# A change to a kernel

A Trainium2 kernel in raw Bass. Each change is traced through the code before it is run; then its result is given, and at the end why.

## The inputs

The reference program's inputs, by name, type and shape:

~~~text
L0_attn_x: float32 [1, 2048, 512]
L0_attn_Wqk_w: float32 [128, 512]
L0_attn_Wqk_b: float32 [128]
L0_attn_Wv_w: float32 [64, 512]
L0_attn_Wv_b: float32 [64]
L0_attn_Wo_w: float32 [512, 64]
L0_attn_Wo_b: float32 [512]
L0_ffn_gate_w: float32 [8, 512]
L0_ffn_gate_b: float32 [8]
L0_ffn_expert_w: float32 [8, 512, 512]
L0_ffn_expert_b: float32 [8, 512]
L0_c: float32 [1, 512]
L0_wmod: float32 [512, 3072]
L1_attn_W_in: float32 [2048, 512]
L1_attn_conv_w: float32 [1024, 4]
L1_attn_conv_b: float32 [1024]
L1_attn_Wx: float32 [64, 1024]
L1_attn_dt_ln_w: float32 [32]
L1_attn_b_ln_w: float32 [16]
L1_attn_c_ln_w: float32 [16]
L1_attn_Wdt: float32 [1024, 32]
L1_attn_dt_bias: float32 [1024]
L1_attn_A: float32 [1024, 16]
L1_attn_D_param: float32 [1024]
L1_attn_W_out: float32 [512, 1024]
L1_ffn_up: float32 [16, 32, 128]
L1_ffn_down: float32 [16, 128, 32]
L1_ffn_perm: int32 [512]
L1_c: float32 [1, 512]
L1_wmod: float32 [512, 3072]
~~~

## The kernel

This version passes the check below. Parts that the changes do not touch are left out, as marked.

~~~python
from contextlib import ExitStack
import concourse.bass as bass
from concourse import mybir
F32 = mybir.dt.float32
BF16 = mybir.dt.bfloat16
U32 = mybir.dt.uint32
I32 = mybir.dt.int32
ALU = mybir.AluOpType
ACT = mybir.ActivationFunctionType
AX = mybir.AxisListType
P = 128
T = 2048
D = 512
KT = D // P
W = 512
NCH = T // W
# ... lines 17 to 20 left out
EXPERTS = 8
LN_EPS = 1e-5
SHIFT_A, SCALE_A, GATE_A, SHIFT_B, SCALE_B, GATE_B = range(6)
DI = 1024
DT = DI // P
NST = 16
RANK = 32
TAPS = 4
SW = 256
# ... lines 30 to 35 stand in the diff
    def sb(name, shape, dt=F32):
        return ctx.enter_context(nc.sbuf_tensor(name, shape, dt))
    return sb
def sem_alloc(ctx, nc, prefix, used=None):
    def sem(name):
        made = ctx.enter_context(nc.semaphore(prefix + "_" + name))
        if used is not None:
            used.append(made)
        return made
    return sem
class LayerNorm:
    def __init__(self, nc, ctx, prefix, consts, psum, stat_bank, x, centred, scale, shift):
        sb, sem = sb_alloc(ctx, nc), sem_alloc(ctx, nc, prefix, consts.used)
        self.nc, self.c, self.x, self.centred = nc, consts, x, centred
        self.scale, self.shift = scale, shift
# ... lines 51 to 98 left out
    def inverse(self, dve):
        dve.wait_ge(self.turn_done, 1)
        turned = self.ps_sd.rearrange("p (t i c) -> p i t c", i=NCH, c=32)
# ... lines 102 to 114 left out
    def modulate(self, act, i):
        nc = self.nc
        act.wait_ge(self.norm_done, i + 1)
        for k in range(KT):
            last = nc.scalar.activation(self.h[:, i % 2, k, :], self.centred[:, k, i * W:(i + 1) * W], ACT.Identity,
                                        bias=self.shift[:, k:k + 1], scale=self.scale[:, k:k + 1])
# ... lines 121 to 123 left out
class Modulation:
    def __init__(self, nc, ctx, layer, d, g, wmod, psum, bank):
        sb, sem = sb_alloc(ctx, nc), sem_alloc(ctx, nc, f"mod{layer}", g.used)
        self.nc, self.layer, self.d, self.g = nc, layer, d, g
# ... lines 128 to 173 left out
    def finish(self, dve):
        nc, step = self.nc, self.step
        mod = self.g.mod[:, self.layer]
        dve.wait_ge(self.col_done, 1)
        for half, n in enumerate((4, 2)):
            turned = self.ps_col[:, half].rearrange("p (k s c) -> p s k c", s=4, c=32)
            nc.vector.tensor_copy(mod[:, 4 * half:4 * half + n, :], turned[:, 0:n, :, 0]).then_inc(step, 1)
        dve.wait_ge(step, 2)
        scales, gates = mod[:, SCALE_A::3, :], mod[:, GATE_A::3, :]
# ... lines 183 to 191 left out
def qkv(nc, d, g, scratch):
    with ExitStack() as ctx:
        sb, sem = sb_alloc(ctx, nc), sem_alloc(ctx, nc, "qkv", g.used)
# ... lines 195 to 202 left out
        psum = ctx.enter_context(nc.psum_tensor("qkv_psum", [P, 8, W], F32))
# ... lines 204 to 208 left out
        weights_in = sem("weights_in")
        x_in = [sem(f"x{i}_in") for i in range(NCH)]
        qk_done, v_done = sem("qk_done"), sem("v_done")
        qk_out, v_out = sem("qk_out"), sem("v_out")
        split = sem("split")
# ... lines 214 to 216 left out
        xsrc = d["x"].rearrange("(k p) t -> p k t", p=P)
# ... lines 218 to 342 left out
def attention(nc, d, g, scratch):
# ... lines 344 to 356 left out
    with ExitStack() as ctx:
        sb, sem = sb_alloc(ctx, nc), sem_alloc(ctx, nc, "att", g.att_used)
# ... lines 359 to 371 left out
        psum = ctx.enter_context(nc.psum_tensor("att_psum", [P, 8, W], F32))
# ... lines 373 to 386 left out
        def head_steps(hh):
            q, k, at = (qst, kst, (hh - 1) * T) if hh else (g.q0, g.k0, 0)
            return q, k, [slice(at + t * P, at + (t + 1) * P) for t in range(KTILES)], [slice(at + j * W, at + (j + 1) * W) for j in range(QC)]
        @block.sync
        def _(sp):
# ... lines 392 to 394 left out
            for hh in range(1, HEADS):
                at = slice((hh - 1) * T, hh * T)
# ... lines 397 to 589 left out
def late_weights(g):
    flat = g.late[:]
    win, wout = KT * 2 * DI, DT * D
    return (flat[:, 0:win].rearrange("p (k m) -> p k m", k=KT), flat[:, win:win + wout].rearrange("p (t m) -> p t m", t=DT),
            flat[:, win + wout:])
def experts(nc, d, g, scratch):
    TT = T // P
# ... lines 597 to 604 stand in the diff
    with ExitStack() as ctx:
        sb, sem = sb_alloc(ctx, nc), sem_alloc(ctx, nc, "moe")
        wo = sb("moe_wo", [HEADS * E + 1, D])
        wos = sb("moe_wo_gated", [FILLED, D])
        wg = sb("moe_wg", [P, KT, EXPERTS])
        bg = sb("moe_bg", [P, EXPERTS])
        be = sb("moe_be", [EXPERTS, D])
# ... lines 612 to 618 stand in the diff
        starts = sb("moe_starts", [P, TT])
        tiles = sb("moe_tiles", [P, TILES])
        rows = sb("moe_rows", [P, len(ROW), D])
        att = sb("moe_att", [FILLED, T])
        rec = sb("moe_rec", [HEADS * E, T])
        turned = rec[0:EXPERTS, :]
        x = sb("moe_x", [P, TT, D])
        h = sb("moe_h", [P, TT, D])
        back = h
        ht = sb("moe_ht", [P, 2, D])
# ... lines 629 to 645 left out
        pos = sb("moe_pos", [P, TT])
        pos_int = sb("moe_pos_int", [P, TT], U32)
# ... lines 648 to 657 stand in the diff
        ps_before, ps_total = psum[:, 6, 0:TT * EXPERTS], psum[:, 7, 0:TT * EXPERTS]
        ps_turn = [psum[0:EXPERTS, b, :] for b in range(NCH)]
# ... lines 660 to 667 stand in the diff
        rows_mm, rows_out, gated, ones_set, att_ready = (sem(n) for n in ("rows_mm", "rows_out", "gated", "ones_set", "att_ready"))
        att_mm, x1_done, stat_done, var_done, sd_done, rstd_done, norm_done, scaled, centred, h_done, ht_mm, ht_out, gate_mm = (sem(n) for n in (
            "att_mm x1_done stat_done var_done sd_done rstd_done norm_done scaled centred h_done ht_mm ht_out gate_mm").split())
        pick, chosen_done, count_mm, place_step, place_done, owner_done = (sem(n) for n in (
            "pick chosen_done count_mm place_step place_done owner_done").split())
        turn_mm, turned_out, bias_mm, biased = (sem(n) for n in "turn_mm turned_out bias_mm biased".split())
        scattered, st_mm, st_out, y_mm, y_done = (sem(n) for n in "scattered st_mm st_out y_mm y_done".split())
# ... lines 675 to 690 stand in the diff
            for semaphore in g.att_used:
                sp.sem_clear(semaphore)
            sp.dma_start(rec[:], scratch.rec.unsqueeze(1).to_broadcast([HEADS, E, T])).then_inc(att_in, 16)
            sp.dma_start(wg[:], d["wg"].rearrange("(k p) m -> p k m", p=P)).then_inc(weights_in, 16)
            sp.dma_start(bg[:], d["bg"].to_broadcast([P, EXPERTS])).then_inc(weights_in, 16)
            for dst, name in CONSTS:
                sp.dma_start(dst[:], d[name]).then_inc(weights_in, 16)
            for i in range(NCH):
                if i >= 2:
                    sp.wait_ge(x_in[i % 2], 16 * (i // 2))
                sp.dma_start(x[:, i * TT // NCH:(i + 1) * TT // NCH], d["xt"][i * W:(i + 1) * W, :].rearrange("(t p) f -> p t f", p=P)).then_inc(x_in[i % 2], 16)
            for b in range(2):
                sp.wait_ge(x_in[b], 16 * NCH // 2)
            sp.wait_ge(zeros_set, 1)
            sp.dma_start(scratch.sorted_h.rearrange("(j p) f -> p j f", p=P), zeros[:].unsqueeze(1).to_broadcast([P, TILES, D])).then_inc(zeroed, 16)
# ... lines 706 to 708 left out
            for j in range(TILES):
                if j >= LOADS:
# ... lines 711 to 724 stand in the diff
            modulated = 0
            for t in range(TT):
                pool.wait_ge(norm_done, t + 1)
                if t in DVE_TILES:
                    pool.wait_ge(h_done, t)
                    pool.sem_inc(h_done, 1)
                    continue
                nc.gpsimd.tensor_tensor(h[:, t], h[:, t], rows[:, ROW[SCALE_B]], ALU.mult).then_inc(scaled, 1)
                modulated += 1
                pool.wait_ge(scaled, modulated)
                nc.gpsimd.tensor_tensor(h[:, t], h[:, t], rows[:, ROW[SHIFT_B]], ALU.add).then_inc(h_done, 1)
            pool.wait_ge(zeroed, 16)
            pool.wait_ge(place_done, 1)
            pool.wait_ge(h_done, TT)
# ... lines 739 to 743 left out
            for t in range(TT):
                if t >= BACKS:
# ... lines 746 to 762 stand in the diff
                        pe.wait_ge(att_ready, n // (TT // NCH) + 1)
# ... lines 764 to 767 left out
                if 0 <= t < TT:
                    pe.wait_ge(h_done, t + 1)
                    if t >= 2:
                        pe.wait_ge(ht_out, t - 1)
                    for k in range(KT):
                        last = nc.tensor.transpose(ps_ht[t % 2][:, k * P:(k + 1) * P], h[:, t, k * P:(k + 1) * P], g.ident[:])
# ... lines 774 to 805 left out
            for j in range(TILES):
# ... lines 807 to 812 left out
                for k in range(KT):
                    last = nc.tensor.matmul(ps_y[j % YSLOTS], ht[:, j % 2, k * P:(k + 1) * P],
# ... lines 815 to 841 stand in the diff
                    nc.scalar.activation(sd[:, n:n + 1], meanvar[:, n, 1:2], ACT.Sqrt, bias=g.ln_eps[:, 0:1]).then_inc(sd_done, 1)
                t = n - 4
                if t >= 0:
                    act.wait_ge(ht_mm, t + 1)
                    if t >= 2:
                        act.wait_ge(gate_mm, t - 1)
                    nc.scalar.copy(ht[:, t % 2], ps_ht[t % 2]).then_inc(ht_out, 1)
            for i in range(NCH):
                act.wait_ge(turn_mm, i + 1)
                nc.scalar.copy(turned[:, i * W:(i + 1) * W], ps_turn[i]).then_inc(turned_out, 1)
# ... lines 852 to 854 left out
            for j in range(TILES):
                act.wait_ge(st_mm, j + 1)
                act.wait_ge(gate_mm, TT)
                if j >= 2:
                    act.wait_ge(y_mm, j - 1)
                nc.scalar.copy(ht[:, j % 2], ps_st[j % 2]).then_inc(st_out, 1)
# ... lines 861 to 863 left out
                store(j)
# ... lines 865 to 894 stand in the diff
            for filled in (att, wos):
# ... lines 896 to 898 left out
            dve.wait_ge(weights_in, 16 * (len(CONSTS) + 2))
            dve.wait_ge(rows_out, len(ROW))
            nc.vector.tensor_tensor(wos[0:HEADS * E + 1], wo[:], rows[0:HEADS * E + 1, ROW[GATE_A]], ALU.mult).then_inc(gated, 1)
            nc.vector.tensor_tensor(bes[:], be[:], rows[0:EXPERTS, ROW[GATE_B]], ALU.mult).then_inc(gated, 1)
# ... lines 903 to 907 left out
            def residual(t):
                if t % (TT // NCH) == 0:
                    i = t // (TT // NCH)
                    dve.wait_ge(x_in[i % 2], 16 * (i // 2 + 1))
                dve.wait_ge(att_mm, t + 1)
                nc.vector.tensor_tensor(x[:, t], x[:, t], ps_a[t % A_BANKS], ALU.add).then_inc(x1_done, 1)
# ... lines 914 to 989 left out
            def add(t):
                dve.wait_ge(back_in[t % BACKS], 16 * (t // BACKS + 1))
                nc.vector.tensor_tensor(x[:, t], x[:, t], back[:, t], ALU.add).then_inc(x2_done, 1)
            def statistics2(t):
                dve.wait_ge(x2_done, t + 1)
                nc.vector.bn_stats(stat[:, t], x[:, t]).then_inc(stat2_done, 1)
            def variance2(t):
                dve.wait_ge(stat2_done, t + 1)
                nc.vector.bn_aggr(meanvar[:, t], stat[:, t]).then_inc(var2_done, 1)
            def inverse2(t):
                dve.wait_ge(sd2_done, t + 1)
# ... lines 1001 to 1007 stand in the diff
            for n in range(TT + 2):
                if 0 <= n - 2 < TT:
                    inverse2(n - 2)
                if n < TT:
                    add(n)
# ... lines 1013 to 1018 left out
def state_space(nc, d, g, scratch):
    ROWS = RANK + 2 * NST
    ST = SW // P
    GROUPS = NST // NG
    J = P // 32
# ... lines 1024 to 1026 left out
    DP = DT // 2
    MP = KT
# ... lines 1029 to 1034 left out
    with ExitStack() as ctx:
        sb, sem = sb_alloc(ctx, nc), sem_alloc(ctx, nc, "ssm")
        win, wout, spare = late_weights(g)
        conv = spare.rearrange("p (t k m) -> p t k m", t=DT, k=TAPS)
        wx = sb("ssm_wx", [P, DT, ROWS])
        wdt = sb("ssm_wdt", [RANK, DI])
# ... lines 1041 to 1044 left out
        dpar = sb("ssm_d", [P, DT])
        lnw = sb("ssm_lnw", [ROWS, 1])
# ... lines 1047 to 1058 stand in the diff
        rwide = sb("ssm_rwide", [P, ST, ROWS])
        normed = sb("ssm_normed", [ROWS, SW])
        bc = sb("ssm_bc", [P, 2, 2, GROUPS, SW])
        delta = sb("ssm_delta", [P, DT, SW])
        du = sb("ssm_du", [P, 2, SW])
        rep = sb("ssm_rep", [P, 2, 2, J, SW])
        scan = sb("ssm_scan", [P, RING, J, SW])
        state = sb("ssm_state", [P, DT, GROUPS, J])
        y = sb("ssm_y", [P, 2, DT, SW])
        psum = ctx.enter_context(nc.psum_tensor("ssm_psum", [P, 8, W], F32))
        ps_y = [psum[:, s, 0:SW] for s in (0, 1)]
# ... lines 1070 to 1088 stand in the diff
              16: ("out", 0), 17: ("out", 1), 19: ("rms", 0), 21: ("step", 0), 22: ("step", 1),
              24: ("step", 2), 25: ("step", 3), 27: ("out", 2), 28: ("out", 3)}
# ... lines 1091 to 1094 left out
        def at(c, q):
# ... lines 1096 to 1103 left out
        ORDER = list(FIRST) + [key for c in range(SCH) for q in range(UNITS) for key in at(c, q)] + [("out", SCH - 1, i) for i in range(MP)]
        PLACE = {key: n for n, key in enumerate(ORDER)}
        def bank(kind, c, i=0):
            return ps_m[PLACE[kind, c, i] % 2]
        def halves(kind, c, i):
            return bank(kind, c, i).rearrange("p (i t) -> p i t", i=2)
        U_COPY, CONV_OUT, GATE_OUT = {3: 0, 4: 1, 7: 2, 9: 3}, {6: 0, 8: 1, 10: 2, 12: 3}, {13: 0, 14: 1, 15: 2, 17: 3}
        SILU, ROWS_OUT, RMS, GATE_SILU, H_OUT = 13, 16, 18, 20, 24
        LATE_GATE, LATE_STEP, LATE_SILU, LATE_DELTA = {2: 2, 4: 3}, {3: 2, 5: 3}, 5, {3: 2, 5: 3}
        STEP_OUT = {24: 0, 25: 1, 27: 2, 28: 3}
# ... lines 1114 to 1128 stand in the diff
                    sp.wait_ge(bc_in[(c - 1) % 2], 64 * ((c - 1) // 2 + 1))
                sp.dma_start(scratch.bc, normed[RANK:ROWS, :]).then_inc(bc_stored, 16)
# ... lines 1131 to 1134 left out
                src = scratch.bc.rearrange("(s k n) t -> n s k t", s=2, n=NG)
                for n in range(NG):
                    sp.dma_start(bc[32 * n:32 * n + 32, c % 2], src[n].unsqueeze(0).to_broadcast([32, 2, GROUPS, SW])).then_inc(bc_in[c % 2], 16)
            def repeat(c, t):
# ... lines 1139 to 1150 left out
                src = scratch.drive[s % 2].rearrange("q (j i) t -> i q j t", j=J)
                for n in range(NG):
# ... lines 1153 to 1164 stand in the diff
                             (wdt, d["wdt"]), (dtb, d["dtb"]), (amat, d["a"]), (select, d["select"])):
                sp.dma_start(dst[:], src).then_inc(weights_in, 16)
# ... lines 1167 to 1170 left out
            for c in range(SCH):
                for t in range(DT):
                    if t == 1 and c >= 2:
                        store(c - 2)
                    if t == 1 and c + 2 < SCH:
                        load_x(c + 2)
                    if t == 2 and c >= 1:
                        load_residual(c - 1)
                    c2, t2 = ahead(c, t)
                    if t == DT - 2 and c + 1 < SCH:
# ... lines 1181 to 1188 stand in the diff
        def _(pool):
            nc.gpsimd.memset(state[:], 0.0).then_inc(zeroed, 1)
            nc.gpsimd.memset(halo[:], 0.0).then_inc(zeroed, 1)
            pool.wait_ge(taps_in, 16 * 2)
            for t in range(DT):
                for k in range(TAPS):
                    nc.gpsimd.tensor_scalar(conv[:, t, k, :], g.ident[:], convw[:, t, k:k + 1], 0.0, ALU.mult, ALU.add).then_inc(diag_done, 1)
            for t in range(DT):
                nc.gpsimd.tensor_scalar(skip[:, t, :], g.ident[:], dpar[:, t:t + 1], 0.0, ALU.mult, ALU.add).then_inc(diag_done, 1)
# ... lines 1198 to 1232 left out
        def _(pe):
# ... lines 1234 to 1293 left out
            def gate_project(c, pair):
                for i in range(2):
                    m = DI + (2 * pair + i) * P
                    for k in range(KT):
                        last = nc.tensor.matmul(halves("gate", c, pair)[:, i], win[:, k, m:m + P], h[:, c % 2, k, :], start=(k == 0), stop=(k == KT - 1))
                last.then_inc(gate_mm, 1)
            def output(c, m):
# ... lines 1301 to 1307 stand in the diff
                Q, s = c * UNITS + q, c * DT + t
                if gr == 0 and s >= 2:
# ... lines 1310 to 1335 left out
            for kind, c, i in FIRST:
                if (kind, i) == ("proj", 0):
                    pe.wait_ge(g.win_in[0], 16)
                if kind == "rows":
                    pe.wait_ge(weights_in, 16 * 8)
                if (kind, i) == ("gate", 0):
# ... lines 1342 to 1348 stand in the diff
                        misc(*key)
                    sum_states(c, q)
            for m in range(MP):
                misc("out", SCH - 1, m)
        @block.scalar
        def _(act):
# ... lines 1355 to 1365 stand in the diff
                act.wait_ge(proj_done, n + 1)
                if n >= 2:
                    act.wait_ge(conv_done, n - 1)
                    act.wait_ge(halo_saved, n - 1)
                nc.scalar.copy(upre[:, pair % 2, :, TAPS - 1:], halves("proj", c, pair)).then_inc(upre_out, 1)
            def copy_conv(c, pair):
                act.wait_ge(conv_done, c * DP + pair + 1)
# ... lines 1373 to 1402 left out
            def step_out(c, pair):
# ... lines 1404 to 1413 left out
                for i in range(2):
                    t = 2 * pair + i
                    nc.scalar.activation(z[:, i], z[:, i], ACT.Abs, bias=dtb[:, t:t + 1]).then_inc(abs_done, 1)
                act.wait_ge(abs_done, 2 * n + 2)
                nc.scalar.activation(z, z, ACT.Exp, scale=-1.0).then_inc(expneg_done, 1)
                act.wait_ge(expneg_done, n + 1)
                nc.scalar.activation(z, z, ACT.Ln, bias=1.0).then_inc(soft_done, 1)
            def copy_gate(c, pair):
                act.wait_ge(gate_mm, c * DP + pair + 1)
                if pair == 0 and c >= 2:
                    act.wait_ge(ygate_done, (c - 1) * DT)
                nc.scalar.copy(gate[:, c % 2, 2 * pair:2 * pair + 2, :], halves("gate", c, pair)).then_inc(gate_out, 1)
            def silu_gate(c):
# ... lines 1427 to 1432 stand in the diff
                    act.wait_ge(dve_input, dve_inputs(c * UNITS))
                nc.scalar.copy(ps_b, bc[:, c % 2, 0, 1::2, :]).then_inc(b_set, 1)
            def decays(c, q):
# ... lines 1436 to 1439 left out
                for half in range(2):
# ... lines 1441 to 1443 left out
                    for i in range(2):
                        j = 2 * half + i
                        nc.scalar.activation(ps_decay[n % HALF_BANKS][:, i], rep[:, s % 2, 0, j, :], ACT.Exp,
                                             scale=amat[:, t, gr, j:j + 1]).then_inc(decay_done, 1)
# ... lines 1448 to 1466 left out
            for c in range(SCH):
                for q in range(UNITS):
# ... lines 1469 to 1483 left out
                    if c + 2 < SCH and q == H_OUT:
# ... lines 1485 to 1488 left out
                        step_out(0, LATE_STEP[q])
                    if c == 0 and q == LATE_SILU:
# ... lines 1491 to 1499 stand in the diff
                n = c * DP + pair
                if n >= 2:
                    dve.wait_ge(conv_done, n - 1)
                if c >= 1:
                    dve.wait_ge(halo_saved, n - DP + 1)
                nc.vector.tensor_reduce(upre[:, pair % 2, :, 0:TAPS - 1], halo[:, 2 * pair:2 * pair + 2, :].unsqueeze(3), AX.X, ALU.max).then_inc(halo_in, 1)
            def save_halo(c, pair):
                n = c * DP + pair
                dve.wait_ge(upre_out, n + 1)
                dve.wait_ge(halo_in, n + 1)
# ... lines 1510 to 1530 left out
            def unit(c, q):
# ... lines 1532 to 1539 left out
                for j in range(J):
                    if j % 2 == 0:
                        dve.wait_ge(decay_done, Q * J + j + 2)
                    nc.vector.tensor_tensor_scan(scan[:, Q % RING, j, :], ps_decay[(2 * Q + j // 2) % HALF_BANKS][:, j % 2], scan[:, Q % RING, j, :],
                                                 state[:, t, gr, j:j + 1], ALU.mult, ALU.add).then_inc(scan_done, 1)
                dve.wait_ge(scan_done, (Q + 1) * J)
                nc.vector.tensor_reduce(state[:, t, gr, :], scan[:, Q % RING, :, SW - 1:SW], AX.X, ALU.max).then_inc(carry_done, 1)
            def gate_y(s):
                c, t = s // DT, s % DT
                dve.wait_ge(summed, s + 1)
                dve.wait_ge(gate_done, c + 1)
# ... lines 1551 to 1562 stand in the diff
                save_halo(0, pair)
            dve.wait_ge(weights_in, 16 * 8)
            rms_norm(0)
            for pair in range(DP - 2):
# ... lines 1567 to 1569 left out
            for c in range(SCH):
                for q in range(UNITS):
                    if c + 1 < SCH:
# ... lines 1573 to 1577 left out
                            rms_norm(c + 1)
                        if q in DELTA:
# ... lines 1580 to 1595 stand in the diff
    UPS, HIDS, YS = len(UP_BANKS), 2, len(Y_BANKS)
    with ExitStack() as ctx:
        sb, sem = sb_alloc(ctx, nc), sem_alloc(ctx, nc, "mlp")
# ... lines 1599 to 1603 left out
        bias = sb("mlp_bias", [P, QUAD, KT])
# ... lines 1605 to 1607 left out
        psum = ctx.enter_context(nc.psum_tensor("mlp_psum", [P, 8, W], F32))
# ... lines 1609 to 1612 left out
        weights_in, rows_done, up_scaled, bias_mm, bias_out = (sem(n) for n in (
            "weights_in", "rows_done", "up_scaled", "bias_mm", "bias_out"))
        x_in = [sem("x_first_in"), sem("x_rest_in")]
# ... lines 1616 to 1714 left out
def build(nc, d, out, stages=STAGES):
    scratch = Consts()
    scratch.parts = nc.dram_tensor("parts", [PARTS, 2 * HEADS * E, T], BF16).ap()
    neg = nc.dram_tensor("negmax_rows", [HEADS, 2, T // P, 4, 32], BF16).ap()
# ... lines 1719 to 1721 left out
    scratch.neg = Rows()
    scratch.num = nc.dram_tensor("att_num", [HEADS * E, T], F32).ap()
    scratch.den = nc.dram_tensor("att_den", [HEADS, T], F32).ap()
# ... lines 1725 to 1731 stand in the diff
    scratch.x3 = nc.dram_tensor("x_after_ssm", [D, T], F32).ap()
    scratch.modb = nc.dram_tensor("mod_rows", [D, 4], F32).ap()
    with ExitStack() as ctx:
        sb = sb_alloc(ctx, nc)
        g = Consts()
# ... lines 1737 to 1742 stand in the diff
        g.ones_row = sb("ones_row", [1, W])
        g.ln_eps = sb("ln_eps", [P, 1])
        g.rms_eps = sb("rms_eps", [P, 1])
        g.mod = sb("mod", [P, 2, 6, KT])
        g.perm = sb("perm", [P, KT], U32)
        g.modp = sb("mod_permuted", [P, KT, 4])
        g.perm_in, g.mod_stored, g.mod_in = (ctx.enter_context(nc.semaphore(n)) for n in ("perm_in", "mod_rows_stored", "mod_permuted_in"))
        with ExitStack() as layer0:
            g.v = layer0.enter_context(nc.sbuf_tensor("v_tokens", [P, T // P * HEADS * E], F32))
            g.q0, g.k0 = (layer0.enter_context(nc.sbuf_tensor(n, [P, T], BF16)) for n in ("q_head0", "k_head0"))
            if stages > 1:
                qkv(nc, d, g, scratch)
            if stages > 2:
# ... lines 1756 to 1761 stand in the diff
                state_space(nc, d, g, scratch)
# ... lines 1763 to 1812 left out
~~~

## The check

Each version is built for the chip and then run in the instruction-level simulator with its race detector on. The run must end, and the outputs must be finite and agree with the reference within bounds. A version can fail by a data race, a semaphore race, a deadlock, NaN or inf, wrong values, a read of memory that it has not written, or a refusal by the build. The simulator fills memory that was never written with NaN and refuses most reads of bytes that still belong to an earlier tile.

## Change 1, to the kernel above

~~~diff
--- before.py
+++ after.py
@@ -30,6 +30,7 @@
 SCH = T // SW
 NG = 4
 SLOTS = 3
+TSLOTS = 4
 RMS_EPS = 1e-6
 MH, MD, MM = 16, 32, 128
 def sb_alloc(ctx, nc):
@@ -597,8 +598,8 @@
     TILES = TT + EXPERTS - 1
     A_BANKS, LAG = 3, 7
     LOADS, YSLOTS, BACKS = 4, 3, 4
-    TSLOTS, TC = 4, SW // P
-    ACT_TILES = range(1, TT, 2)
+    TC = SW // P
+    DVE_NORMS = range(0, TT, 4)
     ROW = {w: i for i, w in enumerate((GATE_A, SCALE_B, SHIFT_B, GATE_B))}
     DVE_TILES = range(1, TT, 4)
     FILLED = 96
@@ -612,7 +613,7 @@
         bes = sb("moe_be_gated", [EXPERTS, D])
         we = g.late[:].rearrange("p (e k m) -> p e k m", e=EXPERTS, k=KT)
         win, wout, spare = late_weights(g)
-        hnt = spare.rearrange("p (s k t) -> p s k t", s=TSLOTS, k=KT)
+        hnt = g.turned[:].rearrange("p (s k t) -> p s k t", s=TSLOTS, k=KT)
         order = sb("moe_order", [P, 2, P])
         first = sb("moe_first", [P, EXPERTS, TT])
         iota = sb("moe_iota", [P, EXPERTS])
@@ -648,10 +649,10 @@
         zeros = sb("moe_zeros", [P, D])
         srt = sb("moe_sorted", [P, LOADS, D])
         y = sb("moe_y", [P, YSLOTS, D])
-        x2t = sb("moe_x2t", [P, TSLOTS, KT, SW])
+        gate_row = sb("moe_gate_row", [P, D])
         shift2 = sb("moe_shift2", [P, TT])
         psum = ctx.enter_context(nc.psum_tensor("moe_psum", [P, 8, W], F32))
-        ps_rows = [psum[:, b, :] for b in (4, 5, 6, 7)]
+        ps_rows = [psum[:, b, :] for b in (4, 5, 6, 7, 3)]
         ps_a = [psum[:, b, :] for b in range(A_BANKS)]
         ps_gate = psum[:, 3, 0:TT * EXPERTS]
         ps_ht = [psum[:, b, :] for b in (4, 5)]
@@ -660,8 +661,7 @@
         ps_bias = [psum[:, b, :] for b in (4, 5)]
         ps_st = [psum[:, b, :] for b in (0, 1)]
         ps_y = [psum[:, b, :] for b in (2, 3, 6)]
-        ps_x2 = [psum[:, b, :] for b in (4, 5, 7)]
-        ps_hn = [psum[:, b, :] for b in (0, 1, 3)]
+        ps_hn = [psum[:, b, :] for b in (4, 5, 7)]
         weights_in, att_in, experts_in, zeros_set, zeroed = (sem(n) for n in (
             "weights_in", "att_in", "experts_in", "zeros_set", "zeroed"))
         x_in = [sem("x_even_in"), sem("x_odd_in")]
@@ -675,16 +675,18 @@
         srt_in = [sem(f"sorted{i}_in") for i in range(LOADS)]
         y_stored = [sem(f"y{i}_stored") for i in range(YSLOTS)]
         back_in = [sem(f"back{i}_in") for i in range(BACKS)]
-        x2_done, x2_mm, x2_out, stat2_done, var2_done, sd2_done, rstd2_done, shift2_done, hn_dve, hn_act, hn_mm, hn_out = (sem(n) for n in (
-            "x2_done x2_mm x2_out stat2_done var2_done sd2_done rstd2_done shift2_done hn_dve hn_act hn_mm hn_out").split())
-        x2_stored, hn_stored = ([sem(f"{n}{s}_stored") for s in range(TSLOTS)] for n in ("x2t", "hnt"))
+        x2_done, wout_gated, x2_stored, stat2_done, var2_done, sd2_done, rstd2_done, shift2_done, hn_dve, hn_act, hn_mm, hn_out = (sem(n) for n in (
+            "x2_done wout_gated x2_stored stat2_done var2_done sd2_done rstd2_done shift2_done hn_dve hn_act hn_mm hn_out").split())
         block = ctx.enter_context(nc.Block())
-        xdst, hdst = (a.rearrange("(k p) t -> p k t", p=P) for a in (scratch.x2, scratch.hn))
+        xdst = scratch.x2.rearrange("(t p) f -> p t f", p=P)
+        hdst = scratch.hn.rearrange("(k p) t -> p k t", p=P)
         CONSTS = ((wo, "wo"), (be, "be"), (order, "order"), (first, "first"), (iota, "iota"), (starts, "starts"), (tiles, "tiles"))
         def normalised(t):
-            if t in ACT_TILES:
-                return hn_act, ACT_TILES.index(t) + 1
-            return hn_dve, t - len(range(1, t, 2)) + 1
+            if t in DVE_NORMS:
+                return hn_dve, DVE_NORMS.index(t) + 1
+            return hn_act, on_act(t) + 1
+        def on_act(t):
+            return t - len([s for s in DVE_NORMS if s < t])
         @block.sync
         def _(sp):
             sp.dma_start(att[0:HEADS * E, :], scratch.num).then_inc(att_in, 16)
@@ -711,14 +713,11 @@
                     sp.wait_ge(st_mm, j - LOADS + 1)
                 sp.dma_start(srt[:, j % LOADS], scratch.sorted_h[j * P:(j + 1) * P, :]).then_inc(srt_in[j % LOADS], 16)
             for i in range(SCH):
-                s, at = i % TSLOTS, slice(i * SW, (i + 1) * SW)
-                sp.wait_ge(x2_out, (i + 1) * TC)
-                sp.dma_start(xdst[:, :, at], x2t[:, s]).then_inc(x2_stored[s], 16)
+                sp.wait_ge(x2_done, (i + 1) * TC)
+                sp.dma_start(xdst[:, i * TC:(i + 1) * TC], x[:, i * TC:(i + 1) * TC]).then_inc(x2_stored, 16)
                 sp.wait_ge(hn_out, (i + 1) * TC)
-                sp.dma_start(hdst[:, :, at], hnt[:, s]).then_inc(hn_stored[s], 16)
-            for s in range(TSLOTS):
-                sp.wait_ge(x2_stored[s], 16 * SCH // TSLOTS)
-                sp.wait_ge(hn_stored[s], 16 * SCH // TSLOTS)
+                sp.dma_start(hdst[:, :, i * SW:(i + 1) * SW], hnt[:, i % TSLOTS]).then_inc(g.hn_stored[i % TSLOTS], 16)
+            sp.wait_ge(x2_stored, 16 * SCH)
         @block.gpsimd
         def _(pool):
             pool.wait_ge(rows_out, len(ROW))
@@ -746,17 +745,21 @@
                     pool.wait_ge(back_in[t % BACKS], 16 * (t // BACKS))
                 pool.indirect_dma_start(back[:, t], None, scratch.sorted_y, bass.IndirectOffsetOnAxis(ap=pos_int[:, t:t + 1], axis=0)
                                         ).then_inc(back_in[t % BACKS], 16)
+            pool.wait_ge(g.win_in[2], 16)
+            for t in range(DT):
+                nc.gpsimd.tensor_tensor(wout[:, t], wout[:, t], gate_row[:], ALU.mult).then_inc(wout_gated, 1)
+            pool.wait_ge(wout_gated, DT)
         @block.tensor
         def _(pe):
-            for i, which in enumerate(ROW):
+            for i, (layer, which) in enumerate([(0, which) for which in ROW] + [(1, GATE_A)]):
                 for k in range(KT):
-                    last = nc.tensor.matmul(ps_rows[i][:, k * P:(k + 1) * P], g.mod[:, 0, which, k:k + 1].to_broadcast([P, P]), g.ident[:],
+                    last = nc.tensor.matmul(ps_rows[i][:, k * P:(k + 1) * P], g.mod[:, layer, which, k:k + 1].to_broadcast([P, P]), g.ident[:],
                                             start=True, stop=True)
                 last.then_inc(rows_mm, 1)
             pe.wait_ge(weights_in, 16 * (len(CONSTS) + 2))
             pe.wait_ge(gated, 2)
             pe.wait_ge(ones_set, 3)
-            pe.wait_ge(rows_out, len(ROW))
+            pe.wait_ge(rows_out, len(ROW) + 1)
             for n in range(TT + LAG + 1):
                 if n < TT:
                     if n % (TT // NCH) == 0:
@@ -815,27 +818,20 @@
                                             we[:, bass.ds(expert, 1), k, :].rearrange("p o m -> p (o m)"), start=(k == 0), stop=(k == KT - 1))
                 last.then_inc(y_mm, 1)
             pe.wait_ge(y_done, TILES)
-            for n in range(TT + 2):
-                if n < TT:
-                    pe.wait_ge(x2_done, n + 1)
-                    if n >= len(ps_x2):
-                        pe.wait_ge(x2_out, n - len(ps_x2) + 1)
-                    for k in range(KT):
-                        last = nc.tensor.transpose(ps_x2[n % len(ps_x2)][:, k * P:(k + 1) * P], x[:, n, k * P:(k + 1) * P], g.ident[:])
-                    last.then_inc(x2_mm, 1)
-                t = n - 2
-                if t >= 0:
-                    pe.wait_ge(*normalised(t))
-                    if t >= len(ps_hn):
-                        pe.wait_ge(hn_out, t - len(ps_hn) + 1)
-                    for k in range(KT):
-                        last = nc.tensor.transpose(ps_hn[t % len(ps_hn)][:, k * P:(k + 1) * P], back[:, t, k * P:(k + 1) * P], g.ident[:])
-                    last.then_inc(hn_mm, 1)
+            for t in range(TT):
+                pe.wait_ge(*normalised(t))
+                if t >= len(ps_hn):
+                    pe.wait_ge(hn_out, t - len(ps_hn) + 1)
+                for k in range(KT):
+                    last = nc.tensor.transpose(ps_hn[t % len(ps_hn)][:, k * P:(k + 1) * P], back[:, t, k * P:(k + 1) * P], g.ident[:])
+                last.then_inc(hn_mm, 1)
         @block.scalar
         def _(act):
             for i in range(len(ROW)):
                 act.wait_ge(rows_mm, i + 1)
                 nc.scalar.copy(rows[:, i], ps_rows[i]).then_inc(rows_out, 1)
+            act.wait_ge(rows_mm, len(ROW) + 1)
+            nc.scalar.copy(gate_row[:], ps_rows[len(ROW)]).then_inc(rows_out, 1)
             for n in range(TT + 4):
                 if n < TT:
                     act.wait_ge(var_done, n + 1)
@@ -865,30 +861,28 @@
             act.wait_ge(y_mm, TILES)
             wsrc = d["win"].rearrange("(k p) m -> p k m", p=P)
             act.dma_start(win[:, :, 0:DI], wsrc[:, :, 0:DI]).then_inc(g.win_in[0], 16)
-            act.dma_start(win[:, :, DI:], wsrc[:, :, DI:]).then_inc(g.win_in[1], 16)
             act.dma_start(wout, d["wout"].rearrange("(k p) m -> p k m", p=P)).then_inc(g.win_in[2], 16)
             def deviation2(t):
                 act.wait_ge(var2_done, t + 1)
                 nc.scalar.activation(sd[:, t:t + 1], meanvar[:, t, 1:2], ACT.Sqrt, bias=g.ln_eps[:, 0:1]).then_inc(sd2_done, 1)
             def normalise2(t):
-                act.wait_ge(shift2_done, ACT_TILES.index(t) + 1)
+                act.wait_ge(shift2_done, on_act(t) + 1)
                 nc.scalar.activation(back[:, t], x[:, t], ACT.Identity, bias=shift2[:, t:t + 1], scale=rstd[:, t:t + 1]).then_inc(hn_act, 1)
-            def put(src, dst, stored, t):
+            def turn_out(t):
                 c, at = t // TC, t % TC * P
+                act.wait_ge(hn_mm, t + 1)
                 if c >= TSLOTS and t % TC == 0:
-                    act.wait_ge(stored[c % TSLOTS], 16 * (c // TSLOTS))
-                return nc.scalar.copy(dst[:, c % TSLOTS, :, at:at + P], src.rearrange("p (k t) -> p k t", k=KT))
+                    act.wait_ge(g.hn_stored[c % TSLOTS], 16 * (c // TSLOTS))
+                nc.scalar.copy(hnt[:, c % TSLOTS, :, at:at + P], ps_hn[t % len(ps_hn)].rearrange("p (k t) -> p k t", k=KT)).then_inc(hn_out, 1)
             for n in range(TT + 4):
+                if n == TT // 2:
+                    act.dma_start(win[:, :, DI:], wsrc[:, :, DI:]).then_inc(g.win_in[1], 16)
                 if 0 <= n - 1 < TT:
                     deviation2(n - 1)
-                if n - 2 in ACT_TILES:
+                if 0 <= n - 2 < TT and n - 2 not in DVE_NORMS:
                     normalise2(n - 2)
-                if 0 <= n - 1 < TT:
-                    act.wait_ge(x2_mm, n)
-                    put(ps_x2[(n - 1) % len(ps_x2)], x2t, x2_stored, n - 1).then_inc(x2_out, 1)
                 if n - 4 >= 0:
-                    act.wait_ge(hn_mm, n - 3)
-                    put(ps_hn[(n - 4) % len(ps_hn)], hnt, hn_stored, n - 4).then_inc(hn_out, 1)
+                    turn_out(n - 4)
         @block.vector
         def _(dve):
             nc.vector.memset(zeros[:], 0.0).then_inc(zeros_set, 1)
@@ -1001,7 +995,7 @@
                 nc.vector.reciprocal(rstd[:, t:t + 1], sd[:, t:t + 1]).then_inc(rstd2_done, 1)
             def normalise2(t):
                 dve.wait_ge(rstd2_done, t + 1)
-                if t in ACT_TILES:
+                if t not in DVE_NORMS:
                     nc.vector.scalar_tensor_tensor(shift2[:, t:t + 1], meanvar[:, t, 0:1], -1.0, rstd[:, t:t + 1], ALU.mult, ALU.mult).then_inc(shift2_done, 1)
                 else:
                     nc.vector.tensor_scalar(back[:, t], x[:, t], meanvar[:, t, 0:1], rstd[:, t:t + 1], ALU.subtract, ALU.mult).then_inc(hn_dve, 1)
@@ -1047,12 +1041,12 @@
         group = sb("ssm_group", [ROWS, 3])
         select = sb("ssm_select", [P, 32])
         skip = sb("ssm_skip", [P, DT, P])
-        x = sb("ssm_x", [P, KT, SW])
-        xres = sb("ssm_xres", [P, KT, SW])
         h = sb("ssm_h", [P, 2, KT, SW])
+        xres = sb("ssm_xres", [P, ST, D])
+        xout = sb("ssm_xout", [P, KT, SW])
         halo = sb("ssm_halo", [P, DT, TAPS - 1])
         upre = sb("ssm_upre", [P, 2, 2, SW + TAPS - 1])
-        u = sb("ssm_u", [P, 2, DT, SW])
+        u = g.turned[:].rearrange("p (b t s) -> p b t s", b=2, t=DT)
         gate = sb("ssm_gate", [P, 2, DT, SW])
         proj = sb("ssm_proj", [ROWS, SW])
         rms = sb("ssm_rms", [P, ST, 3])
@@ -1070,19 +1064,21 @@
         ps_m = [psum[:, s, :] for s in (2, 3)]
         ps_b = psum[:, 4, :].rearrange("p (g t) -> p g t", g=DVE_GROUPS)
         ps_decay = [psum[:, s, :].rearrange("p (j t) -> p j t", j=2) for s in (5, 6, 7)]
-        scale, shift, gates = g.mod[:, 1, SCALE_A], g.mod[:, 1, SHIFT_A], g.mod[:, 1, GATE_A]
-        (weights_in, taps_in, diag_done, zeroed, x_in, h_done, halo_in, halo_saved, proj_done, upre_out, conv_done, conv_out, u_done, wx_done, proj_out, stat_done, rlog_done,
+        scale, shift = g.mod[:, 1, SCALE_A], g.mod[:, 1, SHIFT_A]
+        (weights_in, taps_in, diag_done, zeroed, h_done, halo_in, halo_saved, proj_done, upre_out, conv_done, conv_out, u_done, wx_done, proj_out, stat_done, rlog_done,
          rwide_done, rb_done, normed_done, bc_stored, b_set, wdt_done, abs_done, expneg_done, soft_done, relu_done,
          delta_done, du_done, drive_stored, decay_done, dve_input, pool_input, scan_done, carry_done, read_done, sum_done, summed,
          gate_mm, gate_out, gate_done, ygate_done, out_mm, x3_done, x3_stored, xres_in) = (sem(n) for n in (
-             "weights_in taps_in diag_done zeroed x_in h_done halo_in halo_saved proj_done upre_out conv_done conv_out u_done wx_done proj_out stat_done rlog_done "
+             "weights_in taps_in diag_done zeroed h_done halo_in halo_saved proj_done upre_out conv_done conv_out u_done wx_done proj_out stat_done rlog_done "
              "rwide_done rb_done normed_done bc_stored b_set wdt_done abs_done expneg_done soft_done relu_done "
              "delta_done du_done drive_stored decay_done dve_input pool_input scan_done carry_done read_done sum_done summed "
              "gate_mm gate_out gate_done ygate_done out_mm x3_done x3_stored xres_in").split())
         rep_in = [sem("rep_even_in"), sem("rep_odd_in")]
+        x_in = [sem("x_even_in"), sem("x_odd_in")]
         bc_in = [sem("bc_even_in"), sem("bc_odd_in")]
         block = ctx.enter_context(nc.Block())
-        xsrc, hsrc = (a.rearrange("(k p) t -> p k t", p=P) for a in (scratch.x2, scratch.hn))
+        xsrc = scratch.x2.rearrange("(t p) f -> p t f", p=P)
+        hsrc = scratch.hn.rearrange("(k p) t -> p k t", p=P)
         xdst = scratch.x3.rearrange("(k p) t -> p k t", p=P)
         AT = {0: ("proj", 0), 1: ("proj", 1), 3: ("conv", 0), 4: ("proj", 2), 5: ("conv", 1), 6: ("proj", 3), 7: ("conv", 2),
               9: ("conv", 3), 10: ("gate", 0), 11: ("gate", 1), 12: ("gate", 2), 13: ("rows", 0), 14: ("gate", 3), 15: ("square", 0),
@@ -1114,15 +1110,16 @@
         CARRY_HALO, SAVE_HALO = {1: 0, 2: 1, 6: 2, 8: 3}, {4: 0, 5: 1, 8: 2, 10: 3}
         NORMED = 21
         DELTA = {24: 0, 25: 1, 27: 2, 28: 3}
-        RESIDUAL = {19: 0, 20: 1, 30: 2, 31: 3}
+        OUT_COPY = {19: 0, 20: 1, 30: 2, 31: 3}
         GATE_Y, DRIVE = 2, 1
         def ahead(c, t):
             return (c, t + 2) if t + 2 < DT else (c + 1, t + 2 - DT)
         @block.sync
         def _(sp):
             def load_x(c):
-                sp.wait_ge(h_done, c)
-                sp.dma_start(x[:], hsrc[:, :, c * SW:(c + 1) * SW]).then_inc(x_in, 16)
+                if c >= 2:
+                    sp.wait_ge(gate_mm, (c - 1) * DP)
+                sp.dma_start(h[:, c % 2], hsrc[:, :, c * SW:(c + 1) * SW]).then_inc(x_in[c % 2], 16)
             def bc_rows(c):
                 sp.wait_ge(normed_done, c + 1)
                 if c >= 1:
@@ -1153,12 +1150,15 @@
                     sp.dma_start(rep[32 * n:32 * n + 32, s % 2], src).then_inc(rep_in[s % 2], 16)
             def load_residual(c):
                 if c >= 1:
-                    sp.wait_ge(x3_stored, 16 * c)
-                sp.dma_start(xres[:], xsrc[:, :, c * SW:(c + 1) * SW]).then_inc(xres_in, 16)
+                    sp.wait_ge(out_mm, c * MP)
+                sp.dma_start(xres[:], xsrc[:, c * ST:(c + 1) * ST, :]).then_inc(xres_in, 16)
             def store(c):
                 sp.wait_ge(x3_done, (c + 1) * KT)
-                sp.dma_start(xdst[:, :, c * SW:(c + 1) * SW], xres[:]).then_inc(x3_stored, 16)
+                sp.dma_start(xdst[:, :, c * SW:(c + 1) * SW], xout[:]).then_inc(x3_stored, 16)
+            sp.wait_ge(g.hn_stored[0], 16 * SCH // TSLOTS)
             load_x(0)
+            for s in range(1, TSLOTS):
+                sp.wait_ge(g.hn_stored[s], 16 * SCH // TSLOTS)
             for dst, src in ((convw, d["convw"]), (dpar, d["d"])):
                 sp.dma_start(dst[:], src).then_inc(taps_in, 16)
             for dst, src in ((convb, d["convb"]), (wx, d["wx"].rearrange("(k p) m -> p k m", p=P)), (group, d["group"]), (lnw, d["lnw"]),
@@ -1181,8 +1181,8 @@
                         bc_rows(c + 1)
                     if c2 < SCH:
                         repeat(c2, t2)
+            load_residual(SCH - 1)
             store(SCH - 2)
-            load_residual(SCH - 1)
             store(SCH - 1)
             sp.wait_ge(x3_stored, 16 * SCH)
         @block.gpsimd
@@ -1301,7 +1301,11 @@
                 if m == 0:
                     pe.wait_ge(ygate_done, (c + 1) * DT)
                 for t in range(DT):
-                    last = nc.tensor.matmul(bank("out", c, m)[:, 0:SW], wout[:, t, m * P:(m + 1) * P], y[:, c % 2, t, :], start=(t == 0), stop=(t == DT - 1))
+                    nc.tensor.matmul(bank("out", c, m)[:, 0:SW], wout[:, t, m * P:(m + 1) * P], y[:, c % 2, t, :], start=(t == 0), stop=False)
+                if m == 0:
+                    pe.wait_ge(xres_in, 16 * (c + 1))
+                for s in range(ST):
+                    last = nc.tensor.matmul(bank("out", c, m)[:, s * P:(s + 1) * P], xres[:, s, m * P:(m + 1) * P], g.ident[:], start=False, stop=(s == ST - 1))
                 last.then_inc(out_mm, 1)
             def sum_states(c, q):
                 t, gr = q // GROUPS, q % GROUPS
@@ -1342,7 +1346,6 @@
                     pe.wait_ge(g.win_in[1], 16)
                 misc(kind, c, i)
             pe.wait_ge(diag_done, DT * (TAPS + 1))
-            pe.wait_ge(g.win_in[2], 16)
             for c in range(SCH):
                 for q in range(UNITS):
                     for key in at(c, q):
@@ -1355,11 +1358,9 @@
             def exp_and_log():
                 nc.scalar.preload_act_table_set("natural_log_exp_and_others")
             def modulate(c):
-                act.wait_ge(x_in, 16 * (c + 1))
-                if c >= 2:
-                    act.wait_ge(gate_mm, (c - 1) * DP)
+                act.wait_ge(x_in[c % 2], 16 * (c // 2 + 1))
                 for k in range(KT):
-                    last = nc.scalar.activation(h[:, c % 2, k, :], x[:, k, :], ACT.Identity, bias=shift[:, k:k + 1], scale=scale[:, k:k + 1])
+                    last = nc.scalar.activation(h[:, c % 2, k, :], h[:, c % 2, k, :], ACT.Identity, bias=shift[:, k:k + 1], scale=scale[:, k:k + 1])
                 last.then_inc(h_done, 1)
             def copy_u(c, pair):
                 n = c * DP + pair
@@ -1427,6 +1428,11 @@
                 act.wait_ge(gate_out, (c + 1) * DP)
                 nc.scalar.activation(gate[:, c % 2], gate[:, c % 2], ACT.Silu).then_inc(gate_done, 1)
                 exp_and_log()
+            def copy_out(c, m):
+                act.wait_ge(out_mm, c * KT + m + 1)
+                if m == 0 and c >= 1:
+                    act.wait_ge(x3_stored, 16 * c)
+                nc.scalar.copy(xout[:, m, :], bank("out", c, m)[:, 0:SW]).then_inc(x3_done, 1)
             def set_b(c):
                 act.wait_ge(bc_in[c % 2], 64 * (c // 2 + 1))
                 if c >= 1:
@@ -1491,9 +1497,13 @@
                         silu_gate(0)
                     if c + 1 < SCH and q in STEP_OUT:
                         step_out(c + 1, STEP_OUT[q])
+                    if c >= 1 and q in OUT_COPY:
+                        copy_out(c - 1, OUT_COPY[q])
                     if q == 0:
                         set_b(c)
                     decays(c, q)
+            for m in range(MP):
+                copy_out(SCH - 1, m)
         @block.vector
         def _(dve):
             def carry_halo(c, pair):
@@ -1551,12 +1561,6 @@
                 if c >= 2:
                     dve.wait_ge(out_mm, (c - 1) * KT)
                 nc.vector.tensor_tensor(y[:, c % 2, t, :], ps_y[t % 2], gate[:, c % 2, t, :], ALU.mult).then_inc(ygate_done, 1)
-            def residual(c, m):
-                if m == 0:
-                    dve.wait_ge(xres_in, 16 * (c + 1))
-                dve.wait_ge(out_mm, c * KT + m + 1)
-                nc.vector.scalar_tensor_tensor(xres[:, m, :], bank("out", c, m)[:, 0:SW], gates[:, m:m + 1], xres[:, m, :],
-                                               ALU.mult, ALU.add).then_inc(x3_done, 1)
             dve.wait_ge(zeroed, 2)
             for pair in range(DP):
                 carry_halo(0, pair)
@@ -1580,16 +1584,12 @@
                             step_sizes(c + 1, DELTA[q])
                     if c == 0 and q in LATE_DELTA:
                         step_sizes(0, LATE_DELTA[q])
-                    if c >= 1 and q in RESIDUAL:
-                        residual(c - 1, RESIDUAL[q])
                     if q % GROUPS == GATE_Y and c * DT + q // GROUPS >= 1:
                         gate_y(c * DT + q // GROUPS - 1)
                     if c * UNITS + q + 1 < SCH * UNITS and ON_DVE[(q + 1) % UNITS]:
                         spread(c * UNITS + q + 1)
                     unit(c, q)
             gate_y(SCH * DT - 1)
-            for m in range(KT):
-                residual(SCH - 1, m)
 def permuted_mlp(nc, d, g, scratch, out):
     QUAD = 4
     UP_BANKS, Y_BANKS = (4, 5, 6, 7, 0, 1), (2, 3)
@@ -1725,7 +1725,7 @@
     scratch.rec = nc.dram_tensor("att_den_inv", [HEADS, T], F32).ap()
     scratch.sorted_h = nc.dram_tensor("sorted_rows", [T + (EXPERTS - 1) * P, D], F32).ap()
     scratch.sorted_y = nc.dram_tensor("sorted_results", [T + (EXPERTS - 1) * P, D], F32).ap()
-    scratch.x2 = nc.dram_tensor("x_layer0", [D, T], F32).ap()
+    scratch.x2 = nc.dram_tensor("x_layer0", [T, D], F32).ap()
     scratch.hn = nc.dram_tensor("x_layer0_normalised", [D, T], F32).ap()
     scratch.bc = nc.dram_tensor("bc_rows", [2 * NST, SW], F32).ap()
     scratch.drive = nc.dram_tensor("drive_rows", [2, 2, P, SW], F32).ap()
@@ -1737,6 +1737,7 @@
         g.used = []
         g.att_used = []
         g.win_in = [ctx.enter_context(nc.semaphore(f"{n}_in")) for n in ("win_inner", "win_gate", "wout")]
+        g.hn_stored = [ctx.enter_context(nc.semaphore(f"hn{s}_stored")) for s in range(TSLOTS)]
         g.out_stored = [ctx.enter_context(nc.semaphore(f"out_{b}_stored")) for b in ("even", "odd")]
         g.ident = sb("ident", [P, P])
         g.inv_d = sb("inv_d", [P, P])
@@ -1756,6 +1757,7 @@
                 attention(nc, d, g, scratch)
         with ExitStack() as late:
             g.late = late.enter_context(nc.sbuf_tensor("late_weights", [P, EXPERTS * KT * D], F32))
+            g.turned = late.enter_context(nc.sbuf_tensor("late_turned", [P, 2 * DT * SW], F32))
             if stages > 3:
                 experts(nc, d, g, scratch)
             if stages > 4:
~~~

### Trace

1. Hunks in order.
- `TSLOTS = 4` becomes global; `DVE_NORMS = range(0, 16, 4)` replaces `ACT_TILES`.
- `hnt` moves from `spare` to `g.turned`; `x2t` goes, `gate_row` comes.
- `ps_rows` gains bank 3, `ps_x2` goes, `ps_hn` becomes banks 4, 5, 7.
- Semaphores: `wout_gated`, a single `x2_stored`, global `g.hn_stored`.
- Sync stores `x` token-major; gpsimd scales `wout`; the tensor engine makes a fifth row and drops the x2 transposes; scalar copies `gate_row`, issues half of `win` at `n == 8`, runs `turn_out`.
- In `state_space`, `x` goes, `h` is loaded directly, `xres` is token-major, `xout` is new, `u` aliases `g.turned`; the residual joins the PSUM group; scalar evacuates through `copy_out`; DVE `residual` goes.
- `scratch.x2` becomes `[T, D]`; `g.hn_stored` and `g.turned` are allocated.

2. Shapes. `g.turned` has 2·8·256 = 4096 floats. `hnt` is 4·4·256 and `u` is 2·8·256, both 4096. `SCH = 8`, `TC = 2`. `xdst` takes `[128, 2, 512]` from `x[:, 2i:2i+2]`, and `xsrc` gives the same shape to `xres`.

3. Space in `experts`, in bytes per partition.
- 65536 + 16384 for `late` and `turned`; 8192 for `wo`, `wos`, `be`, `bes`; 1884 for `wg`, `bg`, `order`, `first`, `iota`, `starts`, `tiles`.
- 24576 for `rows`, `att`, `rec`; 65536 for `x`, `h`; 4096 for `ht`; 128 for `pos`, `pos_int`.
- 18496 for `zeros`, `srt`, `y`, `gate_row`, `shift2`. Sum 204828; globals add about 3352, giving 208180.
- The Trainium skill gives about 208 KiB usable, so about 4,600 remain for the tensors in lines 629 to 645, which are left out. `x2t` and `turned` cancel, so growth is 2048. The printed lines show no overflow, but the margin is not proved.

4. Space in `state_space`: `turned` +16 KiB, `u` −16, `x` −4, `xout` +4. Net zero.

5. Fifth row. Could bank 3 collide with `ps_gate`? The PE waits `rows_out, len(ROW) + 1` = 5 before the loop that uses bank 3, so scalar's read is over. Each output column n is sum over p of v[p]·I[p,n], so `gate_row` holds the layer-1 gate along the free dimension. `Modulation` registers its semaphores in `g.used`, while attention uses `g.att_used`; where layer 1 finishes is left out.

6. Pool's `wout[:, t] * gate_row`. Pool itself waited only `rows_out, 4`. Is `gate_row` ordered? The wout DMA follows `act.wait_ge(y_mm, TILES)`; PE reached those products after `rows_out` 5. Pool waits `g.win_in[2]`, so the fifth copy precedes it. The operands are fp32 SBUF, legal for GpSimd. `pool.wait_ge(wout_gated, DT)` holds the block open until the scaling ends, replacing the PE's removed `win_in[2]` wait.

7. Normalisation counts. t=0 gives (hn_dve, 1); t=1 gives on_act 0, count 1; t=5 gives 5−2+1 = 4, since scalar did 1, 2, 3, 5; t=15 gives 15−4+1 = 12. DVE emits `shift2_done` for exactly those tiles in order. PE banks: t=3 waits `hn_out` 1. Banks 4, 5 and 7 were already the post-`y_done` x2 banks.

8. Does scalar block DVE? Scalar at n runs `deviation2(n-1)`, `normalise2(n-2)`, `turn_out(n-4)`. DVE's `inverse2(n-2)` needs deviation n−2, made at scalar's n−1, while scalar's n−2 needs only normalised tile n−6 turned. No cycle arises.

9. `hnt` slot reuse: c=4 waits `g.hn_stored[0]` at 16; sync issued store 0 after `hn_out` 2. Store 4 follows copies made after that wait, so two DMAs on one semaphore never overlap. `x` has no writer after `add`, so the x2 DMA may read beside DVE and scalar; the block waits all 128 counts.

10. Stores crossing the block. `load_x(0)` waits `hn_stored[0]` ≥ 32, which covers chunks 0 and 4. Sync then waits slots 1 to 3 before the taps DMA. Could `u` overwrite `hnt` early? `u` comes from the convolution, whose diagonals Pool builds after `taps_in`, issued after all four waits. That chain reaches scalar through `diag_done` and `conv_done`; the PE's own wait inside conv is left out, though its diagonals are data it must have.

11. In-place `h`. `load_x(2)` waits `gate_mm` 4, after chunk 0's last read of slot 0. Sync meets this at c=0, t=1. Gate pair 3 of chunk 0 is multiplied at PE q=2, once its bank has step 2's `delta_done` from DVE at q=3, so units up to q=2 must run; these use t=0. t=0 has already issued `repeat(0,2)`, so the earlier repeats should be out, though lines 1167 to 1170 are left out. For c≥1 `at(c, q)` appears to place gates a chunk ahead. `modulate(c)` waits 16·(c//2+1) on its parity semaphore: 16 for 0 and 1, 64 for 6 and 7.

12. Residual matmuls. The first wout matmul has `start=True` over columns 0:256; the later identity products, `start=False`, hit columns 0:128 and 128:256 whose written bits are set, so they add. With `xres[:, s, m*P:...]` stationary the result is [feature, token], as wanted. `stop` has no hardware effect by the Trainium skill's PSUM page.

13. `xres` reuse: `load_residual(k)` waits `out_mm` 4k, covering PE reads of chunk k−1; PE waits `xres_in` 16(c+1). At c=1, t=2 sync loads residual 0, ahead of the repeat for t=4 that q=16 needs, so out 0 is fed.

14. Scalar `copy_out`. At chunk c, q=19 it waits out 0 from PE q=16; q=20, 30, 31 match 17, 27, 28. PE's rms at q=19 reuses out 0's bank, freed at scalar q=19 before `decays`. `step_out` precedes `copy_out` in an iteration, and out 2 at q=27 needs step 2's `delta_done`, which DVE gives after scalar's `step_out` at q=27. None of the waits named here points forward. `xout`: `copy_out(c,0)` waits 16c, and `store(c-1)` is issued at sync chunk c+1, t=1. Chunk c's outputs run in chunk c+1, q=16 on, so this is in time.

15. Tail: `load_residual(7)` waits `out_mm` 28, then `store(6)`, then `store(7)`. `copy_out(7,0)` waits 112, from store 6. With the old order kept, nothing would gain; this order also terminates. The removed DVE `residual` carried `xres_in` and `out_mm` waits; y reuse keeps its own `out_mm, (c-1)*KT`.

16. Weighing. Every printed new access has an ordering line. The riskiest is `u` over `hnt` with stores in flight, covered by the four `g.hn_stored` waits before the taps DMA. The remaining doubts are the 2 KiB growth against hidden tensors and the hidden bank waits, whose `x3_done` counts stay the same. The forecast is a pass.

Verdict before the run: it passes the check (chance of passing: 77 in 100).

### Result

The version passed the check. It also gave the right result on a Trainium2 chip.

## Why change 1 passed

A near version failed with a semaphore race:

~~~text
SemaphoreRace: SP (I-7778) increments semaphore 246:ssm_x_in from 16 to 32 and is not ordered after Activation (I-12949)'s wait for it >= 16, which can be met by SP (I-7764) (incremented it to 16) and also by this update: on hardware the wait may pass after either.
~~~

From that version to this one:

~~~diff
--- before.py
+++ after.py
@@ -1066,13 +1066,14 @@
         ps_decay = [psum[:, s, :].rearrange("p (j t) -> p j t", j=2) for s in (5, 6, 7)]
         scale, shift = g.mod[:, 1, SCALE_A], g.mod[:, 1, SHIFT_A]
-        (weights_in, taps_in, diag_done, zeroed, x_in, h_done, halo_in, halo_saved, proj_done, upre_out, conv_done, conv_out, u_done, wx_done, proj_out, stat_done, rlog_done,
+        (weights_in, taps_in, diag_done, zeroed, h_done, halo_in, halo_saved, proj_done, upre_out, conv_done, conv_out, u_done, wx_done, proj_out, stat_done, rlog_done,
          rwide_done, rb_done, normed_done, bc_stored, b_set, wdt_done, abs_done, expneg_done, soft_done, relu_done,
          delta_done, du_done, drive_stored, decay_done, dve_input, pool_input, scan_done, carry_done, read_done, sum_done, summed,
          gate_mm, gate_out, gate_done, ygate_done, out_mm, x3_done, x3_stored, xres_in) = (sem(n) for n in (
-             "weights_in taps_in diag_done zeroed x_in h_done halo_in halo_saved proj_done upre_out conv_done conv_out u_done wx_done proj_out stat_done rlog_done "
+             "weights_in taps_in diag_done zeroed h_done halo_in halo_saved proj_done upre_out conv_done conv_out u_done wx_done proj_out stat_done rlog_done "
              "rwide_done rb_done normed_done bc_stored b_set wdt_done abs_done expneg_done soft_done relu_done "
              "delta_done du_done drive_stored decay_done dve_input pool_input scan_done carry_done read_done sum_done summed "
              "gate_mm gate_out gate_done ygate_done out_mm x3_done x3_stored xres_in").split())
         rep_in = [sem("rep_even_in"), sem("rep_odd_in")]
+        x_in = [sem("x_even_in"), sem("x_odd_in")]
         bc_in = [sem("bc_even_in"), sem("bc_odd_in")]
         block = ctx.enter_context(nc.Block())
@@ -1119,5 +1120,5 @@
                 if c >= 2:
                     sp.wait_ge(gate_mm, (c - 1) * DP)
-                sp.dma_start(h[:, c % 2], hsrc[:, :, c * SW:(c + 1) * SW]).then_inc(x_in, 16)
+                sp.dma_start(h[:, c % 2], hsrc[:, :, c * SW:(c + 1) * SW]).then_inc(x_in[c % 2], 16)
             def bc_rows(c):
                 sp.wait_ge(normed_done, c + 1)
@@ -1358,5 +1359,5 @@
                 nc.scalar.preload_act_table_set("natural_log_exp_and_others")
             def modulate(c):
-                act.wait_ge(x_in, 16 * (c + 1))
+                act.wait_ge(x_in[c % 2], 16 * (c // 2 + 1))
                 for k in range(KT):
                     last = nc.scalar.activation(h[:, c % 2, k, :], h[:, c % 2, k, :], ACT.Identity, bias=shift[:, k:k + 1], scale=scale[:, k:k + 1])
~~~

The most fragile place is the direct load into `h`. `load_x(0)` and `load_x(1)` both skip `gate_mm`, because `if c >= 2:` guards it, so both transfers can be in flight. The near version counted both on one `x_in`. Its message shows an Activation wait for >= 16 that can be met by SP (I-7764) and also by SP (I-7778), which takes the semaphore from 16 to 32. The message prints no chunk numbers, but the counts name them: the first two increments are the loads of chunks 0 and 1, and only `modulate(0)` waits for `16 * (c + 1)` = 16.

Here the increment goes to `x_in[c % 2]` and the wait is `16 * (c // 2 + 1)`. Within one parity, `load_x(2)` first waits `gate_mm` 4. Chunk 0's gate products use modulated `h`, and `modulate(0)` has already waited for 16; the PE's own `h_done` wait is left out.

The kernel before the change was safe with one semaphore because `load_x` waited `h_done, c`: one load at a time.

The rule is in the message and in the Trainium skill's DMA page: up to 16 engines finish independently, so a later DMA's increments can fill an earlier one's count. One semaphore is needed per in-flight slot when a wait counts only the earlier load.

The trace in hindsight. Step 11 decided it, in part: it has the parity wait, "16 for 0 and 1, 64 for 6 and 7", and `gate_mm` 4 before `load_x(2)`, all correct on recount. It never asks whether `load_x(0)` and `load_x(1)` overlap, which is why two semaphores are needed; step 9 asks that only of `g.hn_stored`.

Step 8's "needs only" is too narrow: that scalar iteration also waits `var2_done` and, for its own tiles, `shift2_done`, both from DVE for earlier tiles, and the rest of DVE's loop (lines 1013 to 1018) is left out. Steps 3, 5, 10, 11 and 14 lean on left-out lines: hidden tensors, the end of layer 1, the conv wait, the placement of early loads and gates, and bank order. The pass settles the doubt of step 3 about the roughly 4,600 bytes left and, for this build and its checked run, the hidden bank waits named in step 16.

To carry over. When a change turns a single-buffered DMA load into a double-buffered one, check whether two loads can be in flight on one semaphore; if a wait between them is gone and a wait counts only the earlier load, give each slot its own semaphore and recount the waits per slot.
